# A change to a kernel

A Trainium2 kernel in raw Bass. Each change is traced through the code before it is run; then its result is given, and at the end why.

## The inputs

The reference program's inputs, by name, type and shape:

~~~text
x: float32 [16, 32, 128]
ctx_768: float32 [16, 512, 96]
L0_xattn_W_d2v: float32 [128, 96]
L0_xattn_b_d2v: float32 [128]
L0_xattn_W_img: float32 [128, 128]
L0_xattn_b_img: float32 [128]
L0_xattn_W_txt: float32 [128, 128]
L0_xattn_b_txt: float32 [128]
L0_xattn_W_att0: float32 [64, 128]
L0_xattn_b_att0: float32 [64]
L0_xattn_W_att1: float32 [64, 128]
L0_xattn_b_att1: float32 [64]
L0_xattn_W_f1: float32 [512, 256]
L0_xattn_b_f1: float32 [512]
L0_xattn_W_f2: float32 [128, 512]
L0_xattn_b_f2: float32 [128]
L0_attn_W_q: float32 [128, 128]
L0_attn_W_k: float32 [32, 128]
L0_attn_W_v: float32 [32, 128]
L0_attn_W_o: float32 [128, 128]
L0_ffn_gate_w1: float32 [128, 128]
L0_ffn_gate_b1: float32 [128]
L0_ffn_gate_w2: float32 [8, 128]
L0_ffn_gate_b2: float32 [8]
L0_ffn_W1: float32 [512, 128]
L0_ffn_b1: float32 [512]
L0_ffn_W2: float32 [128, 512]
L0_ffn_b2: float32 [128]
L0_ffn_TW1: float32 [8, 512, 128]
L0_ffn_Tb1: float32 [8, 512]
L0_ffn_TW2: float32 [8, 128, 512]
L0_ffn_Tb2: float32 [8, 128]
L1_xattn_Wq: float32 [128, 128]
L1_xattn_bq: float32 [128]
L1_xattn_Wk: float32 [96, 128]
L1_xattn_bk: float32 [128]
L1_xattn_Wv: float32 [96, 128]
L1_xattn_bv: float32 [128]
L1_xattn_Wo: float32 [128, 128]
L1_xattn_bo: float32 [128]
L1_attn_Wq: float32 [128, 128]
L1_attn_bq: float32 [128]
L1_attn_Wk: float32 [128, 128]
L1_attn_bk: float32 [128]
L1_attn_Wv: float32 [128, 128]
L1_attn_bv: float32 [128]
L1_attn_Wm: float32 [128, 128]
L1_attn_bm: float32 [128]
L1_ffn_w_freq_real: float32 [128, 128]
L1_ffn_w_freq_imag: float32 [128, 128]
L1_ffn_bias: float32 [128]
~~~

## The kernel

This version passes the check below. Parts that the changes do not touch are left out, as marked.

~~~python
import numpy as np
import concourse.bass as bass
from concourse import mybir
from contextlib import ExitStack
B, S, D = 16, 32, 128
P, DC = 512, 96
N = B * S
T = N // 128
CP = B * P
NCH = CP // 512
FF = 512
FC = FF // 128
E = 8
E1 = E + 1
H, HD = 16, 8
R = 4
LN_EPS = 1e-5
HEAD_SCALE = float(HD) ** -0.5
OFFSET = 1152.0
MAGIC = 1.5 * 2.0 ** 23 + 0x6400 + 128
ROUND = 1.5 * 2.0 ** 23
F16_TOP = 2048.0
MAX_FACTOR = 1024.0
MAX_FACTOR_PAIR = float(np.full(2, MAX_FACTOR, np.float16).view(np.float32)[0])
CLIP = 10000.0
X_COLS = {"d2v": (0, 128), "img": (128, 128), "txt": (256, 128), "att0": (384, 64),
          "att1": (448, 64), "f1": (512, 1024), "f2": (1536, 512)}
X_COUNT = [DC * D, D * D, D * D, D * 64, D * 64, 2 * D * FF, FF * D]
A_NAMES = ["q0", "k0", "v0", "o0", "gate1", "wo", "q1", "k1", "v1", "m1", "wr", "wi", "wk", "wv"]
A_COL = {n: 128 * i for i, n in enumerate(A_NAMES)}
A_WQR = 128 * len(A_NAMES)
A_G2 = A_WQR + 512
A_END = A_G2 + E
C_ID, C_COS, C_SIN = 0, 128, 192
C_HM, C_RM, C_MK0, C_MK1 = 256, 260, 264, 392
C_DC, C_DS, C_DCN, C_DSN, C_CNT = 520, 648, 776, 904, 1032
C_END = 1040
K_D2V, K_IMG, K_ATT, K_F1, K_G1, K_Z = 0, 1, 2, 3, 7, 8
K_BK, K_BV, K_BQR = 9, 10, 11
K_Q1, K_K1, K_V1 = 15, 16, 17
K_B1, K_TB1 = 18, 22
K_END = K_TB1 + FC * E
R_TXT, R_A0, R_A1, R_F2, R_BO, R_BM, R_FB, R_B2, R_G2 = (128 * i for i in range(9))
R_BQ = R_G2 + E
R_END = R_BQ + 128
Y_BANK = ((6, 7, 0), (1, 2, 3))
def perceiver(nc, x_in, ctx_in, wx_in, wa_in, w1_in, w2_in, const_in, cols_in, rows_in, out):
    f32, bf16, f16 = mybir.dt.float32, mybir.dt.bfloat16, mybir.dt.float16
    ALU, ACT, AX = mybir.AluOpType, mybir.ActivationFunctionType, mybir.AxisListType.X
    ctx = ExitStack()
    with ctx:
        def sb(name, shape, dt=f32):
            return ctx.enter_context(nc.sbuf_tensor(name, shape, dt))
        def sem(name):
            return ctx.enter_context(nc.semaphore(name))
        cx = sb("cx", [128, CP])
        yq = sb("yq", [128, CP])
        big = sb("big", [128, 2, CP])
        w1 = sb("w1", [128, E1 * FF])
        wa = sb("wa", [128, A_END])
        sa = sb("sa", [128, 2048 + B * R * 36])
        tern = sb("tern", [128, 2048], bf16)
        cst = sb("cst", [128, C_END])
        cols = sb("cols", [128, K_END])
        rows = sb("rows", [128, R_END])
        ones = sb("ones", [128, 128])
        identh = sb("identh", [128, 128], f16)
        mparts = sb("mparts", [128, 2, R, 3], f16)
# ... lines 69 to 82 left out
        mhalf = sb("mhalf", [128, T])
        sm = sb("sm", [128, 464])
        diag = sb("diag", [128, 128])
        avg = sb("avg", [128, B])
# ... lines 87 to 98 left out
        PS = ctx.enter_context(nc.psum_tensor("PS", [128, 8, 512], f32))
        kv_off = xT[:, 0:128]
        wx = sa[:, 0:2048]
        ft = mix[:, 256:512].rearrange("p (a b) -> p a b", a=2)
        kexp = sa[:, 0:2048].rearrange("p (h n) -> p h n", h=4)
# ... lines 104 to 117 left out
        khl = yq[:, :].bitcast(f16).rearrange("p (two n) -> p two n", two=2)
        kst = big[:, :, :].rearrange("p a n -> p (a n)").bitcast(f16).rearrange("p (r n) -> p r n", r=R)
        ident = cst[:, C_ID:C_ID + 128]
        hm = cst[:, C_HM:C_HM + 4]
        rm = cst[:, C_RM:C_RM + 4]
        M_V, M_G, M_SI, M_INV = 0, 20, 30, 40
        M_ABS, M_WS, M_TH, M_NTH = 50, 58, 66, 74
        M_SC = 82
        M_NMX, M_DEN, M_RD = 96, 104, 112
        M_Z4, M_RD64 = 124, 128
        M_AL, M_BE, M_ES, M_BKS, M_BQS, M_QB = 192, 193, 194, 195, 196, 200
        M_ABC = 204
        M_MX = 208
        M_HM = 224
        M_MAG, M_WA = 250, 251
        M_SAM = 256
        M_BND = 320
        M_LO, M_HI = M_BND + 6, M_BND + 7
        M_NAN = 336
        S_BANK, ST_BANK, M_BANK, O_BANK = (0, 1, 2), (3, 4), 7, (5, 6)
        def s1(i, n=1):
            return sm[:, i:i + n]
        KEYS_AFTER_ROUND = (((2, 2), (3, 3)), ((6, 2), (7, 3), (8, 4), (9, 5)))
        KEYS_IN_FF = ((10, 4), (11, 6), (12, 0), (13, 1), (14, 2), (15, 3))
        VALUES = (tuple((c, c % 4) for c in range(8)),
                  tuple((c, 4 + (c - 8) % 3) for c in range(8, 11)),
                  tuple((c, 5 + c % 2) for c in range(11, NCH)))
        LAG_T, LAG_O, ROWS_AT = 8, 13, 2
        VALUE_STEPS = [(b, r) for b in range(3) for r in range(1, R)][:len(VALUES[2])]
        P_BANK = (4, 6)
        MIX_BANK = (6, 7, 4, 5)
        def pt(i):
            return pt8[:, i % 12, :] if i % 12 < 8 else pt4[:, i % 12 - 8, :]
        def head_queries(r, h):
            return qe[0:96, r, :, 32 * h:32 * h + 32]
        def split_queries(r):
            return qs16[0:96, r, :].rearrange("p (b q) -> p b q", q=S)
        def col(i, n=1):
            return cols[:, i:i + n]
        def row(i, n=128):
            return rows[:, i:i + n]
        def A(name, p=128):
            return wa[0:p, A_COL[name]:A_COL[name] + 128]
        def TW(name):
            c, n = X_COLS[name]
            return tern[:, c:c + n]
        names = ["ld_x", "ld_ones", "ld_wx", "ld_wa", "ld_w1", "ld_w2", "ld_cst", "ld_cols", "ld_rows", "ld_tb2", "kst_done",
                 "out_done", "consts", "casts", "wabs", "ws_ps", "ln_veps", "ln_rstd", "ln_out", "gm_diag", "gm_ps",
                 "ternary", "txt_q", "txt_tp", "txt_qT", "txt_ps", "fk_tok", "fk_tp", "fkT",
                 "scale_ready", "f2_scale", "vp_ev", "ft_ok", "ctx_sums", "clip_step", "flag_ok", "nan_ok", "quant_dve", "quant_act", "quant_pool", "ctx_mm", "ctx_ev",
                 "kv_off_ps", "kv_mm", "kv_ev", "sc_ps", "sc_max", "sc_exp", "sc_tp", "sc_tev", "sc_teva", "pv_ps", "pv_read",
                 "f1_in", "f1_tp", "f1_qT", "f1_ps", "f1_ev", "f2_qd", "f2_qa", "f2_ps", "x_up", "x_tile", "x_done", "k_plain", "k_evp",
                 "xt_ps", "xt_ev", "xrep_ok", "qk_ps", "q_ev", "k_evd", "k_eva", "v_ps", "v_ev", "vones", "sa_ps", "sa_sub", "sa_exp",
                 "sa_tp", "sa_tevd", "sa_teva", "sa_pv", "sa_o", "ot_ps", "ot_ev", "wo_ps",
                 "g_ps", "g_relu", "g_x", "g_bc_ps", "z_ready", "u_ps", "u_pre", "u_act", "y_ps", "y_used",
                 "kp_ps", "kp_h", "kp_l", "vp_ps", "bound_in", "bound_ps", "scales_ok", "root_in", "root",
                 "lq_ps", "lq_ev", "lq_low", "lq_e", "lq_e2", "lq_e3", "key_ones", "ls_ps", "ls_max", "ls_parts", "split", "sum_step", "ls_rows_ps", "ls_rows", "lt_raw", "lt_clipped",
                 "lt_ps", "lt_exp", "lo_ps", "den_sum", "nan_marks", "nan_max",
                 "ft_ps", "lin_ps", "lin_ok", "fin_ps", "dve_link", "act_link", "pool_link"]
        s = {n: sem(n) for n in names}
        ld_ws = [sem(f"ld_ws{e}") for e in range(1, E1)]
        ld_ctx = [sem(f"ld_ctx{i}") for i in range(8)]
        block = ctx.enter_context(nc.Block())
        def chunk(c):
            return slice(512 * c, 512 * c + 512)
        def tile(t):
            return slice(128 * t, 128 * t + 128)
        @block.sync
        def _(sp):
            sp.dma_start(x[:, :, :], x_in.rearrange("(t p) d -> p t d", p=128)).then_inc(s["ld_x"], 16)
            sp.dma_start(cst[:, :], const_in).then_inc(s["ld_cst"], 16)
            sp.dma_start(wx, wx_in).then_inc(s["ld_wx"], 16)
            sp.dma_start(cols[:, :], cols_in).then_inc(s["ld_cols"], 16)
            w = CP // 8
            sp.dma_start(cx[DC:DC + 1, :], ctx_in[DC:DC + 1, :]).then_inc(s["ld_ones"], 16)
            for i in range(8):
                sp.dma_start(cx[0:DC, i * w:(i + 1) * w], ctx_in[0:DC, i * w:(i + 1) * w]).then_inc(ld_ctx[i], 16)
            sp.dma_start(rows[:, :], rows_in[:, 0:R_END]).then_inc(s["ld_rows"], 16)
            sp.dma_start(wa[:, :], wa_in).then_inc(s["ld_wa"], 16)
            sp.dma_start(w1[:, 0:FF], w1_in[:, 0:FF]).then_inc(s["ld_w1"], 16)
            sp.wait_ge(s["f2_ps"], 1)
            sp.dma_start(tb2, rows_in[:, R_END:R_END + E * D]).then_inc(s["ld_tb2"], 16)
            sp.wait_ge(s["pv_ps"], 2 * T)
            sp.wait_ge(s["kp_h"], NCH)
            sp.wait_ge(s["kp_l"], NCH)
            for r in range(R):
                for part in range(3):
                    sp.dma_start(kst[32 * part:32 * part + 32, r, :],
                                 khl[32 * r:32 * r + 32, part % 2, :]).then_inc(s["kst_done"], 16)
            sp.wait_ge(s["kst_done"], 3 * R * 16)
            sp.dma_start(w2, w2_in.rearrange("p (c e d) -> p c e d", c=FC, e=E1)).then_inc(s["ld_w2"], 16)
            sp.wait_ge(s["sa_pv"], 1)
            for e in range(1, E1):
                sp.dma_start(w1[:, e * FF:(e + 1) * FF], w1_in[:, e * FF:(e + 1) * FF]).then_inc(ld_ws[e - 1], 16)
            for t in range(T):
                sp.wait_ge(s["x_done"], t + 1)
                sp.dma_start(out[128 * t:128 * t + 128, :], x[:, t, :]).then_inc(s["out_done"], 16)
            sp.wait_ge(s["out_done"], 16 * T)
        @block.gpsimd
        def _(pool):
            links = [0]
            def link(ins):
                links[0] += 1
                ins.then_inc(s["pool_link"], 1)
                pool.wait_ge(s["pool_link"], links[0])
            def rstd_of(n):
                pool.wait_ge(s["ln_veps"], n + 1)
                pool.tensor_tensor(rstd[:, :], veps[:, :], mhalf[:, :], ALU.pow).then_inc(s["ln_rstd"], 1)
            pool.memset(mhalf[:, :], -0.5)
            link(pool.memset(sm[:, :], 0.0))
            pool.memset(s1(M_MAG), MAGIC)
            pool.memset(s1(M_QB + 2), 0.5)
            pool.memset(noff[:, :], -OFFSET)
            pool.memset(ones[:, :], 1.0).then_inc(s["consts"], 1)
            rstd_of(0)
            pool.wait_ge(s["ld_cst"], 16)
            pool.tensor_copy(identb[:, :], ident)
            pool.tensor_copy(identh[:, :], ident)
            pool.tensor_copy(maskb[:, :, :], cst[:, C_MK0:C_MK0 + 256].rearrange("p (a b) -> p a b", a=2))\
                .then_inc(s["casts"], 1)
            def quantise(layer, src, pn):
                pool.wait_ge(s["scale_ready"], layer + 1)
                for c in range(1, NCH, 4):
                    pool.tensor_scalar(yq[0:pn, chunk(c)], src[0:pn, chunk(c)], sm[0:pn, M_INV + layer:M_INV + layer + 1],
                                       MAGIC, ALU.mult, ALU.add).then_inc(s["quant_pool"], 1)
            def last_keys_head(k):
                pool.wait_ge(s["k_plain"], k + 1)
                pool.tensor_scalar(kexp[:, 3, :], mix[:, :], hm[:, 3:4], 1.0, ALU.mult, ALU.mult).then_inc(s["k_evp"], 1)
            def value_ones(k):
                for b in range(B):
                    last = pool.tensor_copy(vexp[:, b, :, 32:36], rm.unsqueeze(1).broadcast_to([128, R, 4]))
                last.then_inc(s["vones"], 1)
            quantise(0, cx, DC)
            quantise(1, big[:, 0, :], 128)
            quantise(2, big[:, 0, :], 128)
            pool.wait_ge(s["root_in"], 1)
            pool.tensor_tensor(s1(M_QB + 1), s1(M_QB), s1(M_QB + 2), ALU.pow).then_inc(s["root"], 1)
            value_ones(0)
            rstd_of(1)
            last_keys_head(0)
            pool.wait_ge(s["pv_ps"], 2 * T)
            pool.wait_ge(s["k_evp"], 1)
            link(pool.memset(big[96:99, 0, :], MAX_FACTOR_PAIR))
            rstd_of(2)
            pool.wait_ge(s["ln_rstd"], 3)
            pool.memset(big[96:99, 1, :], MAX_FACTOR_PAIR).then_inc(s["key_ones"], 1)
            pool.wait_ge(s["key_ones"], 1)
            pool.wait_ge(s["u_ps"], FC)
            value_ones(1)
            rstd_of(3)
            for r in range(R):
                pool.wait_ge(s["lq_low"], r + 1)
                pool.tensor_scalar(head_queries(r, 3), split_queries(r), hm[0:96, 3:4], 1.0, ALU.mult, ALU.mult)\
                    .then_inc(s["lq_e3"], 1)
            rstd_of(4)
            last_keys_head(1)
            rstd_of(5)
        @block.scalar
        def _(act):
            links = [0]
            def link(ins):
                links[0] += 1
                ins.then_inc(s["act_link"], 1)
                act.wait_ge(s["act_link"], links[0])
            def affine(o, i, scale=1.0, bias=0.0, func=ACT.Identity, **kw):
                return nc.scalar.activation(o, i, func, bias=bias, scale=scale, **kw)
            act.wait_ge(s["ld_wx"], 16)
            act.wait_ge(s["consts"], 1)
            for n, (c, w) in enumerate(X_COLS.values()):
                last = nc.scalar.activation(big[:, 0, c:c + w], wx[:, c:c + w], ACT.Abs, accum_out=s1(M_ABS + n))
            last.then_inc(s["wabs"], 1)
            def quantise(layer, src, pn):
                act.wait_ge(s["scale_ready"], layer + 1)
                for c in range(3, NCH, 4):
                    affine(yq[0:pn, chunk(c)], src[0:pn, chunk(c)], scale=sm[0:pn, M_INV + layer:M_INV + layer + 1],
                           bias=sm[0:pn, M_MAG:M_MAG + 1]).then_inc(s["quant_act"], 1)
            def ctx_evacuate(layer, bias, with_sum=False):
                for c in range(NCH):
                    act.wait_ge(s["ctx_mm"], NCH * layer + c + 1)
                    kw = {"accum_out": avg[:, c:c + 1]} if with_sum else {}
                    affine(big[:, 0, chunk(c)], PS[:, c % 4, :], scale=s1(M_SC + layer), bias=bias, **kw)\
                        .then_inc(s["ctx_ev"], 1)
            act.wait_ge(s["ld_ones"], 16)
            for b in range(B):
                act.wait_ge(ld_ctx[b // 2], 16)
                last = affine(big[0:DC + 1, 1, chunk(b)], cx[0:DC + 1, chunk(b)], accum_out=csum[0:DC + 1, b:b + 1])
            last.then_inc(s["ctx_sums"], 1)
            quantise(0, cx, DC)
            act.wait_ge(s["ld_cols"], 16)
            ctx_evacuate(0, col(K_D2V))
            act.wait_ge(s["ld_wa"], 16)
            nc.scalar.activation(mix[:, 0:128], A("wk"), ACT.Abs)
            nc.scalar.activation(mix[:, 128:256].rearrange("p (r n) -> p r n", r=R),
                                 wa[:, A_WQR:A_WQR + 512].rearrange("p (r n) -> p r n", r=R)[:, :, 0:32],
                                 ACT.Square).then_inc(s["bound_in"], 1)
            act.wait_ge(s["ft_ps"], 1)
            nc.scalar.copy(ft[:, 0, :], PS[:, 4, 0:128])
            affine(ft[:, 1, :], PS[:, 4, 128:256], scale=-1.0).then_inc(s["ft_ok"], 1)
            act.wait_ge(s["txt_tp"], 1)
            nc.scalar.copy(qT[:, :], PS[:, 6, 0:256].bitcast(bf16)).then_inc(s["txt_qT"], 1)
            quantise(1, big[:, 0, :], 128)
            ctx_evacuate(1, col(K_IMG), True)
            act.wait_ge(s["lin_ps"], 1)
            nc.scalar.copy(lin[:, :], PS[:, 6, 384:512]).then_inc(s["lin_ok"], 1)
            quantise(2, big[:, 0, :], 128)
            ctx_evacuate(2, col(K_ATT))
            def key_high(c, bank):
                act.wait_ge(s["kp_ps"], c + 1)
                affine(khl[:, 0, chunk(c)], PS[:, bank, :], scale=s1(M_AL)).then_inc(s["kp_h"], 1)
            act.wait_ge(s["scales_ok"], 1)
            for j in range(2):
                act.wait_ge(s["fk_tp"], j + 1)
                affine(xT[:, :], PS[:, 7, :], scale=float(D) ** -0.5).then_inc(s["fkT"], 1)
                for t in range(T):
# ... lines 332 to 334 left out
                    nc.scalar.activation(work[:, t, :], PS[:, t, :], ACT.Exp, bias=s1(M_NMX + t),
                                         accum_out=s1(M_DEN + t)).then_inc(s["sc_exp"], 1)
                for t in range(1, T, 2):
                    act.wait_ge(s["sc_tp"], T * j + t + 1)
# ... lines 339 to 353 left out
            for c, bank in KEYS_IN_FF[2:]:
                key_high(c, bank)
            def context_values(part, step=None):
                for c, bank in VALUES[part] if step is None else VALUES[part][step:step + 1]:
                    act.wait_ge(s["vp_ps"], c + 1)
                    nc.scalar.copy(cx[:, chunk(c)], PS[:, bank, :]).then_inc(s["vp_ev"], 1)
            context_values(0)
            def rows_to_features(n):
                act.wait_ge(s["xt_ps"], n)
                nc.scalar.copy(xT[:, :], PS[:, 7, :]).then_inc(s["xt_ev"], 1)
            def self_attention(k):
                act.wait_ge(s["qk_ps"], 2 * k + 1)
                affine(qTs[:, :], PS[:, 4, :], bias=col(K_Q1) if k else 0.0).then_inc(s["q_ev"], 1)
                act.wait_ge(s["k_plain"], k + 1)
                affine(kexp[:, 2, :], mix[:, :], scale=hm[:, 2:3]).then_inc(s["k_eva"], 1)
                def values(half):
                    act.wait_ge(s["v_ps"], 2 * k + half + 1)
                    b0 = 8 * (1 - half)
                    src = PS[:, 4 + b0 // 4:6 + b0 // 4, :].rearrange("p a (b r c) -> p (a b) r c", b=4, r=R)
                    for h in range(4):
                        affine(vexp[:, b0:b0 + 8, :, 8 * h:8 * h + 8], src[:, :, :, 8 * h:8 * h + 8],
                               scale=rm[:, h:h + 1]).then_inc(s["v_ev"], 1)
# ... lines 376 to 385 left out
                act.wait_ge(s["ot_ps"], k + 1)
                affine(xT[:, :], PS[:, 6, :], bias=col(K_V1) if k else 0.0).then_inc(s["ot_ev"], 1)
            rows_to_features(1)
            self_attention(0)
# ... lines 390 to 423 left out
        def _(dve):
            V = nc.vector
            links = [0]
            def link(ins):
                links[0] += 1
                ins.then_inc(s["dve_link"], 1)
                dve.wait_ge(s["dve_link"], links[0])
            def layer_norm(n, out_tile, done=None, product=None, stats=True):
                for t in range(T if stats else 0):
                    if product is not None:
                        ps_sem, k = product
                        dve.wait_ge(ps_sem, T * k + t + 1)
                        V.tensor_tensor(x[:, t, :], x[:, t, :], PS[:, t, 0:128], ALU.add).then_inc(s["x_tile"], 1)
                        n_tiles[0] += 1
                        if t:
                            dve.wait_ge(s["x_tile"], n_tiles[0] - 1)
                            V.bn_stats(bn[:, t - 1, :], x[:, t - 1, :])
                        if t == T - 1:
                            dve.wait_ge(s["x_tile"], n_tiles[0])
                            last = V.bn_stats(bn[:, t, :], x[:, t, :])
                    else:
                        last = V.bn_stats(bn[:, t, :], x[:, t, :])
                if stats:
                    link(last)
                for t in range(T):
                    last = V.bn_aggr(mv[:, t, :], bn[:, t, :])
                link(last)
                V.tensor_scalar(veps[:, :], mv[:, :, 1], LN_EPS, None, ALU.add).then_inc(s["ln_veps"], 1)
                dve.wait_ge(s["ln_rstd"], n + 1)
                for t in range(T):
                    last = V.tensor_scalar(out_tile[:, t, :], x[:, t, :], mv[:, t, 0:1], rstd[:, t:t + 1],
                                           ALU.subtract, ALU.mult)
                    if done is not None:
                        last.then_inc(done, 1)
                if done is None:
                    link(last)
            n_gmax, n_tiles = [0], [0]
            def maximum_of(i):
                n_gmax[0] += 1
                dve.wait_ge(s["gm_ps"], n_gmax[0])
                link(V.tensor_reduce(s1(M_G + i), PS[:, 7, 0:128], AX, ALU.max))
            def scales_of(i, ws):
                link(V.tensor_scalar(s1(M_SI + i), s1(M_G + i), 1e-8, 1.0 / 127.0, ALU.max, ALU.mult))
                V.tensor_tensor(s1(M_SC + i), s1(ws), s1(M_SI + i), ALU.mult)
                return V.reciprocal(s1(M_INV + i), s1(M_SI + i))
            def global_scale(i, ncols, ws, meanwhile=None):
                if ncols > 1:
                    link(V.tensor_reduce(s1(M_V + 18), s1(M_V, ncols), AX, ALU.max))
                v = s1(M_V + 18) if ncols > 1 else s1(M_V)
                V.tensor_scalar(diag[:, :], ident, v, None, ALU.mult).then_inc(s["gm_diag"], 1)
                if meanwhile is not None:
                    meanwhile()
                maximum_of(i)
                return scales_of(i, ws)
            dve.wait_ge(s["ld_x"], 16)
            dve.wait_ge(s["consts"], 1)
            layer_norm(0, xn)
            link(V.tensor_reduce(s1(M_V), xn[:, :, :].rearrange("p t d -> p (t d)"), AX, ALU.max,
                                 apply_absolute_value=True))
            dve.wait_ge(s["ld_cst"], 16)
            V.tensor_scalar(diag[:, :], ident, s1(M_V), None, ALU.mult).then_inc(s["gm_diag"], 1)
            def ctx_maxima(i0, i1):
                for i in range(i0, i1):
                    w = CP // 8
                    dve.wait_ge(ld_ctx[i], 16)
                    last = V.tensor_reduce(sm[0:DC, M_V + i:M_V + i + 1], cx[0:DC, i * w:(i + 1) * w], AX, ALU.max,
                                           apply_absolute_value=True)
                return last
            def ternary_of(which):
                for n, (c, w) in enumerate(X_COLS.values()):
                    if n in which:
                        last = V.tensor_scalar(tern[:, c:c + w], wx[:, c:c + w], s1(M_NTH + n), None, ALU.is_lt)
                link(last)
                for n, (c, w) in enumerate(X_COLS.values()):
                    if n in which:
                        V.scalar_tensor_tensor(tern[:, c:c + w], wx[:, c:c + w], s1(M_TH + n), tern[:, c:c + w],
                                               ALU.is_gt, ALU.subtract).then_inc(s["ternary"], 1)
            dve.wait_ge(s["gm_diag"], 1)
            link(V.memset(s1(M_V, 16), 0.0))
            ctx_maxima(0, 2)
            maximum_of(3)
            link(ctx_maxima(2, 8))
            def weight_scales():
                dve.wait_ge(s["ws_ps"], 1)
                link(V.tensor_tensor(s1(M_WS, 7), PS[:, 6, 0:7], cst[:, C_CNT:C_CNT + 7], ALU.mult))
                link(V.tensor_scalar(s1(M_WS, 7), s1(M_WS, 7), 1e-5, None, ALU.max))
                V.tensor_scalar(s1(M_TH, 7), s1(M_WS, 7), 0.5, None, ALU.mult)
                V.tensor_copy(sm[0:64, M_WA:M_WA + 1], sm[0:64, M_WS + 3:M_WS + 4])
                V.tensor_copy(sm[64:128, M_WA:M_WA + 1], sm[64:128, M_WS + 4:M_WS + 5])
                link(V.tensor_scalar(s1(M_NTH, 7), s1(M_WS, 7), -0.5, None, ALU.mult))
                ternary_of((0,))
            for layer in range(3):
                src, pn = (cx, DC) if layer == 0 else (big[:, 0, :], 128)
                if layer:
                    for c in range(NCH):
                        dve.wait_ge(s["ctx_ev"], NCH * (layer - 1) + c + 1)
                        last = V.tensor_reduce(s1(M_V + c), big[:, 0, chunk(c)], AX, ALU.max, apply_absolute_value=True)
                    link(last)
                last = global_scale(layer, 8 if layer == 0 else NCH, (M_WS, M_WS + 1, M_WA)[layer],
                                    weight_scales if layer == 0 else None)
                last.then_inc(s["scale_ready"], 1)
                dve.wait_ge(s["scale_ready"], layer + 1)
                for c in range(0, NCH, 2):
                    V.tensor_scalar(yq[0:pn, chunk(c)], src[0:pn, chunk(c)], sm[0:pn, M_INV + layer:M_INV + layer + 1],
                                    MAGIC, ALU.mult, ALU.add).then_inc(s["quant_dve"], 1)
                if layer == 0:
                    link(scales_of(3, M_WS + 2))
                    link(V.tensor_scalar(tmp[:, :, :], xn[:, :, :], s1(M_INV + 3), ROUND, ALU.mult, ALU.add))
                    V.tensor_scalar(qb[:, :, :], tmp[:, :, :], ROUND, None, ALU.subtract).then_inc(s["txt_q"], 1)
                    ternary_of((1, 2, 3, 4))
                elif layer == 1:
                    dve.wait_ge(s["kv_off_ps"], 1)
                    dve.wait_ge(s["ft_ok"], 1)
                    V.tensor_copy(kv_off, PS[:, 4, 256:384])
                    dve.wait_ge(s["txt_ps"], 1)
                    dve.wait_ge(s["ld_rows"], 16)
                    V.scalar_tensor_tensor(fused[:, :, :], PS[:, 5, :].rearrange("p (t d) -> p t d", t=T), s1(M_SC + 3),
                                           row(R_TXT).unsqueeze(1).broadcast_to([128, T, D]), ALU.mult, ALU.add)
            def bound_step(n):
                if n == 0:
                    V.tensor_reduce(s1(M_BND), PS[:, 6, 0:128], AX, ALU.max)
                    V.tensor_reduce(s1(M_BND + 1), PS[:, 6, 128:256], AX, ALU.max)
                    V.tensor_scalar(s1(M_BND + 3), s1(M_G), 1.0, None, ALU.max)
                    link(V.tensor_reduce(s1(M_BND + 2), row(R_BQ), AX, ALU.max, apply_absolute_value=True))
                elif n == 1:
                    V.tensor_tensor(s1(M_BND + 4), s1(M_BND), s1(M_BND + 3), ALU.mult)
                    V.tensor_scalar(s1(M_QB), s1(M_BND + 1), float(D), None, ALU.mult).then_inc(s["root_in"], 1)
                    V.tensor_scalar(meanv[:, :], PS[:, 6, 256:256 + B], 1.0 / P, None, ALU.mult)
                elif n == 2:
                    dve.wait_ge(s["root"], 1)
                    link(V.tensor_tensor(s1(M_BND + 5), s1(M_QB + 1), s1(M_BND + 2), ALU.add))
                    link(V.tensor_scalar(s1(M_BND + 4, 2), s1(M_BND + 4, 2), 1e-30, 1.0 / F16_TOP, ALU.max, ALU.mult))
                elif n == 3:
                    V.reciprocal(s1(M_AL, 2), s1(M_BND + 4, 2))
# ... lines 558 to 568 left out
            dve.wait_ge(s["lin_ok"], 1)
            dve.wait_ge(s["ld_cols"], 16)
            for c in range(NCH):
                dve.wait_ge(s["kv_mm"], c + 1)
                V.tensor_tensor(big[:, 1, chunk(c)].rearrange("p (k n) -> p k n", k=4),
                                PS[:, 4 + c % 2, :].rearrange("p (k n) -> p k n", k=4),
                                kv_off.unsqueeze(1).broadcast_to([128, 4, 128]), ALU.add).then_inc(s["kv_ev"], 1)
                if c % 2:
                    bound_step(c // 2)
            def key_low(c, bank):
                dve.wait_ge(s["kp_h"], c + 1)
                V.scalar_tensor_tensor(khl[:, 1, chunk(c)], PS[:, bank, :], s1(M_AL), khl[:, 0, chunk(c)],
                                       ALU.mult, ALU.subtract).then_inc(s["kp_l"], 1)
            for j in range(2):
                if j:
                    V.memset(tmp[:, :, 0:64], 0.0)
                else:
                    V.memset(tmp[:, :, 64:128], 0.0)
                V.tensor_tensor(tmp[:, :, 64 * j:64 * j + 64], fused[:, :, 0:64], fused[:, :, 64:128], ALU.add)\
# ... lines 588 to 591 left out
                for t in range(T):
                    dve.wait_ge(s["sc_ps"], T * j + t + 1)
                    V.tensor_reduce(s1(M_NMX + t), PS[:, t, :], AX, ALU.max, negate=True).then_inc(s["sc_max"], 1)
                dve.wait_ge(s["fk_tok"], j + 1)
                V.scalar_tensor_tensor(fused[:, :, :], row(R_A0 + 128 * j).unsqueeze(1).broadcast_to([128, T, D]), 0.1,
# ... lines 597 to 625 left out
            link(last)
            global_scale(6, FC, M_WS + 6).then_inc(s["f2_scale"], 1)
            dve.wait_ge(s["f2_scale"], 1)
            for fc in (0, 2):
# ... lines 630 to 680 left out
            def add_bias(r):
                link(V.tensor_tensor(x[:, :, :], x[:, :, :], row(r).unsqueeze(1).broadcast_to([128, T, D]), ALU.add))
# ... lines 683 to 707 left out
            add_bias(R_B2)
            dve.wait_ge(s["ld_tb2"], 16)
            for e in range(E):
                for t in range(T):
# ... lines 712 to 747 left out
            def clip(i):
                sc = PS[:, S_BANK[i % 3], :]
                V.tensor_copy(mix[:, :], sc).then_inc(s["clip_step"], 1)
                dve.wait_ge(s["clip_step"], 3 * i + 1)
                V.tensor_tensor(mix[:, :], mix[:, :], mix[:, :], ALU.not_equal).then_inc(s["clip_step"], 1)
                dve.wait_ge(s["clip_step"], 3 * i + 2)
                V.tensor_reduce(s1(M_NAN + 64 + i), mix[:, :], AX, ALU.max)
                V.tensor_scalar(sc, sc, s1(M_LO), s1(M_HI), ALU.max, ALU.min).then_inc(s["clip_step"], 1)
                dve.wait_ge(s["clip_step"], 3 * i + 3)
            def clip_transposed(i):
                dve.wait_ge(s["lt_raw"], i + 1)
                sc = PS[:, ST_BANK[i % 2], :]
                V.tensor_scalar(sc, sc, s1(M_LO), s1(M_HI), ALU.max, ALU.min).then_inc(s["lt_clipped"], 1)
            def split_maximum(b, n):
                k = b % 2
# ... lines 763 to 791 left out
            def sum_denominators(g):
                dve.wait_ge(s["lo_ps"], 2 * g + 2)
                V.tensor_reduce(s1(M_NAN + g), PS[:, O_BANK[g % 2], 256:512], AX, ALU.add).then_inc(s["den_sum"], 1)
# ... lines 795 to 827 left out
            dve.wait_ge(s["nan_marks"], 1)
            V.tensor_reduce(s1(M_V), s1(M_NAN, 128), AX, ALU.max).then_inc(s["nan_max"], 1)
            sum_heads(g, 2)
            dve.wait_ge(s["nan_max"], 1)
            V.tensor_scalar(diag[:, :], ident, s1(M_V), None, ALU.mult).then_inc(s["gm_diag"], 1)
            sum_heads(g, 3)
            sum_heads(g, 4)
            dve.wait_ge(s["gm_ps"], n_gmax[0] + 1)
            V.tensor_reduce(s1(M_V + 1), PS[:, 7, 0:128], AX, ALU.max).then_inc(s["nan_max"], 1)
            sum_heads(g, 5)
            dve.wait_ge(s["nan_max"], 2)
# ... lines 839 to 856 left out
        def _(pe):
            def mm(o, lhsT, rhs, start=True, stop=True, **kw):
                return nc.tensor.matmul(o, lhsT, rhs, start=start, stop=stop, **kw)
            n_gmax = [0]
            def spread_max():
                n_gmax[0] += 1
                pe.wait_ge(s["gm_diag"], n_gmax[0])
                mm(PS[:, 7, 0:128], ones[:, :], diag[:, :]).then_inc(s["gm_ps"], 1)
            def transpose_rows(bank, src, idm, f=None):
                for t in range(T):
                    o = PS[:, bank, tile(t)] if f is None else PS[:, bank, 0:256].bitcast(bf16)[:, tile(t)]
                    last = nc.tensor.transpose(o, src[:, t, :], idm)
                return last
            pe.wait_ge(s["consts"], 1)
            spread_max()
            pe.wait_ge(s["wabs"], 1)
            mm(PS[:, 6, 0:7], ones[:, :], s1(M_ABS, 7)).then_inc(s["ws_ps"], 1)
            def quantised(layer, c):
                if c % 2 == 0:
                    pe.wait_ge(s["quant_dve"], 8 * layer + c // 2 + 1)
                elif c % 4 == 1:
                    pe.wait_ge(s["quant_pool"], 4 * layer + c // 4 + 1)
                else:
                    pe.wait_ge(s["quant_act"], 4 * layer + c // 4 + 1)
            cosm, sinm = cst[:, C_DC:C_DC + 128], cst[:, C_DS:C_DS + 128]
            cosn, nsinn = cst[:, C_DCN:C_DCN + 128], cst[:, C_DSN:C_DSN + 128]
            att = tern[:, 384:512]
            noff4 = noff[:, :].unsqueeze(1).broadcast_to([128, 4, 128])
            for layer in range(3):
                w = (TW("d2v")[0:DC, :], TW("img"), att)[layer]
                pn = DC if layer == 0 else 128
                if layer == 1:
                    pe.wait_ge(s["ld_wa"], 16)
                    mm(PS[:, 4, 0:128], A("wr"), cosm, stop=False)
                    mm(PS[:, 4, 0:128], A("wi"), sinm, start=False)
                    mm(PS[:, 4, 128:256], A("wi"), cosn, stop=False)
                    mm(PS[:, 4, 128:256], A("wr"), nsinn, start=False).then_inc(s["ft_ps"], 1)
                    pe.wait_ge(s["casts"], 1)
                    pe.wait_ge(s["txt_q"], 1)
                    transpose_rows(6, qb, identb[:, :], 1).then_inc(s["txt_tp"], 1)
                spread_max()
                if layer == 1:
                    pe.wait_ge(s["txt_qT"], 1)
                    for t in range(T):
                        last = mm(PS[:, 5, tile(t)], qT[:, tile(t)], TW("txt"))
                    last.then_inc(s["txt_ps"], 1)
                    mm(PS[:, 4, 256:384], noff[:, :], att).then_inc(s["kv_off_ps"], 1)
                    pe.wait_ge(s["bound_in"], 1)
                    pe.wait_ge(s["ctx_sums"], 1)
                    mm(PS[:, 6, 0:128], ones[:, :], mix[:, 0:128])
                    mm(PS[:, 6, 128:256], ones[:, :], mix[:, 128:256])
                    mm(PS[:, 6, 256:256 + B], A("wv", DC + 1), csum[0:DC + 1, :]).then_inc(s["bound_ps"], 1)
                if layer == 2:
                    pe.wait_ge(s["ft_ok"], 1)
                    mm(PS[:, 6, 384:512], ft[:, 0, :], cosn, stop=False)
                    mm(PS[:, 6, 384:512], ft[:, 1, :], sinm, start=False).then_inc(s["lin_ps"], 1)
                pe.wait_ge(s["ternary"], 5 if layer else 1)
                for c in range(NCH):
                    quantised(layer, c)
                    if NCH * layer + c >= 4:
                        pe.wait_ge(s["ctx_ev"], NCH * layer + c - 3)
                    mm(PS[:, c % 4, :], w, y16[0:pn, chunk(c)], stop=False)
                    mm(PS[:, c % 4, :], w, noff4[0:pn], start=False).then_inc(s["ctx_mm"], 1)
                    if layer == 2:
                        if c >= 2:
# ... lines 922 to 926 left out
            def keys(c, bank):
                mm(PS[:, bank, :], wk, cx[0:DC + 1, chunk(c)]).then_inc(s["kp_ps"], 1)
            for j in range(2):
                pe.wait_ge(s["fk_tok"], j + 1)
                transpose_rows(7, tmp, ident).then_inc(s["fk_tp"], 1)
                pe.wait_ge(s["fkT"], j + 1)
                pe.wait_ge(s["ctx_ev"], 3 * NCH)
                pe.wait_ge(s["kv_ev"], NCH)
                for t in range(T):
                    if j:
                        pe.wait_ge(s["kp_l"], t + 1)
                    for b in range(4):
                        c = 128 * t + 32 * b
                        last = mm(PS[32 * b:32 * b + 32, t, :], xT[:, c:c + 32], big[:, 0, chunk(4 * t + b)])
                    last.then_inc(s["sc_ps"], 1)
                def transposed(t):
                    pe.wait_ge(s["sc_exp"], T * j + t + 1)
                    if t >= 2:
                        if t % 2:
                            pe.wait_ge(s["sc_teva"], 2 * j + 1)
                        else:
                            pe.wait_ge(s["sc_tev"], 2 * j + 1)
                    for k in range(4):
                        last = nc.tensor.transpose(PS[:, 4 + t % 2, tile(k)], work[:, t, tile(k)], ident)
                    last.then_inc(s["sc_tp"], 1)
                def mixed(t):
                    if t % 2:
                        pe.wait_ge(s["sc_teva"], 2 * j + t // 2 + 1)
                    else:
                        pe.wait_ge(s["sc_tev"], 2 * j + t // 2 + 1)
                    for k in range(4):
                        for b in range(4):
                            c = 512 * (4 * t + b) + 128 * k + 64 * j
                            last = mm(PS[32 * b:32 * b + 32, MIX_BANK[t], 0:128],
                                      wt[:, t, 128 * k + 32 * b:128 * k + 32 * b + 32],
                                      big[:, 1, c:c + 64].unsqueeze(1).broadcast_to([128, 2, 64]),
                                      start=(k == 0), stop=(k == 3))
                    last.then_inc(s["pv_ps"], 1)
# ... lines 965 to 985 left out
            for fc in range(FC):
                pe.wait_ge(s["kp_l"], 6 if fc < 2 else 5 + fc)
                mm(PS[:, fc, :], TW("f1")[:, 128 * fc:128 * fc + 128], qT[:, :], stop=False)
                mm(PS[:, fc, :], TW("f1")[:, FF + 128 * fc:FF + 128 * fc + 128], avg_rows, start=False)\
# ... lines 990 to 1005 left out
            last.then_inc(s["f2_ps"], 1)
            def context_values(part, step=None):
                for n, (c, bank) in enumerate(VALUES[part] if step is None else VALUES[part][step:step + 1]):
                    n += step or 0
                    if part == 0 and c < 4:
                        pe.wait_ge(s["kp_l"], 13 + c)
                    elif n >= (4, 3, 2)[part]:
                        pe.wait_ge(s["vp_ev"], c - (3, 2, 1)[part])
                    for k in range(4):
                        a = 512 * c + 128 * k
                        last = mm(PS[:, bank, tile(k)], cx[0:DC + 1, a:a + 128], wv)
                    last.then_inc(s["vp_ps"], 1)
            context_values(0)
            def rows_to_features(n, src):
                for t in range(T):
                    pe.wait_ge(s["ln_out"], T * (n - 1) + t + 1)
                    last = nc.tensor.transpose(PS[:, 7, tile(t)], src[:, t, :], ident)
                last.then_inc(s["xt_ps"], 1)
            def self_attention(k):
# ... lines 1025 to 1027 left out
                mm(PS[:, 5, :], A(kk), xT[:, :]).then_inc(s["qk_ps"], 1)
                def values(half):
                    for b in range(8 * (1 - half), 8 * (2 - half)):
                        last = mm(PS[:, 4 + b // 4, tile(b % 4)],
                                  xrep[:, tile(b)], A(v))
                    last.then_inc(s["v_ps"], 1)
# ... lines 1034 to 1071 left out
                pe.wait_ge(s["sa_o"], k + 1)
                transpose_rows(6, tmp, ident).then_inc(s["ot_ps"], 1)
                pe.wait_ge(s["ot_ev"], k + 1)
                for t in range(T):
# ... lines 1076 to 1082 left out
            def hidden(fc, e):
                return mm(PS[:, 2 + fc, :], w1[:, FF * e + 128 * fc:FF * e + 128 * fc + 128],
                          zz[:, e - 1, :] if e else xT[:, :], start=(e == 0), stop=(e == E))
            pe.wait_ge(s["ld_w1"], 16)
            pe.wait_ge(s["vp_ev"], len(VALUES[0]) + len(VALUES[1]))
            hidden(0, 0)
            hidden(1, 0)
            pe.wait_ge(s["g_x"], 1)
            mm(PS[:, 1, 0:128], ones[:, :], mix[:, 0:128]).then_inc(s["g_bc_ps"], 1)
            hidden(2, 0)
            hidden(3, 0)
            for fc in range(FC):
# ... lines 1095 to 1099 left out
                last.then_inc(s["u_ps"], 1)
            pe.wait_ge(s["ld_w2"], 16)
            for t in range(T):
                if t >= 2:
# ... lines 1104 to 1117 left out
            def scores(i):
                b, r = i // R, i % R
                if i >= 3:
                    pe.wait_ge(s["ls_max"], i - 2)
                if b == 0:
                    pe.wait_ge(s["lq_ev"], r + 1)
                    pe.wait_ge(s["lq_e"], 2 * r + 2)
                    pe.wait_ge(s["lq_e2"], r + 1)
                    pe.wait_ge(s["lq_e3"], r + 1)
                mm(PS[:, S_BANK[i % 3], :], qe[0:96, r, b, :], kst[0:96, r, chunk(b)]).then_inc(s["ls_ps"], 1)
            def maxima_rows(b):
                pe.wait_ge(s["ls_parts"], b + 1)
                if b >= 1:
                    pe.wait_ge(s["ls_rows"], b)
                for r in range(R):
                    last = mm(PS[96:99, M_BANK, tile(r)], mparts[:, b % 2, r, :], identh[:, :])
                last.then_inc(s["ls_rows_ps"], 1)
# ... lines 1135 to 1139 left out
                def products(p0, p1, start):
                    for k in range(4):
                        last = mm(PS[:, ST_BANK[i % 2], tile(k)], kst[p0:p1, r, 512 * b + 128 * k:512 * b + 128 * k + 128],
                                  qe[p0:p1, r, b, :], start=start and k == 0, skip_group_check=True)
                    return last
# ... lines 1145 to 1150 left out
            def outputs(b, k):
# ... lines 1152 to 1168 left out
                if k == 3:
                    last.then_inc(s["lo_ps"], 1)
            pe.wait_ge(s["kst_done"], 3 * R * 16)
            pe.wait_ge(s["key_ones"], 1)
            for n in range(R * B + LAG_O):
# ... lines 1174 to 1212 left out
def _pad(a, rows=128):
    z = np.zeros((rows, a.shape[1]), np.float32)
    z[:a.shape[0]] = a
    return z
def kernel(**inputs):
# ... lines 1218 to 1223 left out
    def rep_heads(w):
        return np.repeat(w.reshape(R, 1, HD, D), 4, axis=1).reshape(D, D).T
    wx = np.concatenate([_pad(v[X + "W_d2v"].T), v[X + "W_img"].T, v[X + "W_txt"].T, v[X + "W_att0"].T,
                         v[X + "W_att1"].T, v[X + "W_f1"].T[:128], v[X + "W_f1"].T[128:]]
                        + [v[X + "W_f2"].T[128 * c:128 * c + 128] for c in range(FC)], axis=1)
    wqr = np.tile(v[X1 + "Wq"].reshape(D, R, 1, 32), (1, 1, 4, 1)).reshape(D, 512)
# ... lines 1230 to 1240 left out
    cols = np.concatenate([c1(v[X + "b_d2v"]), c1(v[X + "b_img"]),
                           c1(np.concatenate([v[X + "b_att0"], v[X + "b_att1"]])), c1(v[X + "b_f1"]),
                           c1(v[F0 + "gate_b1"]), np.zeros((128, 3), np.float32),
                           c1(np.tile(v[X1 + "bq"].reshape(R, 1, 32), (1, 4, 1)).reshape(512)),
# ... lines 1245 to 1250 left out
    arrays = {
        "x_in": v["x"].reshape(N, D), "ctx_in": np.concatenate([v["ctx_768"].reshape(CP, DC).T, np.ones((1, CP), np.float32)]), "wx_in": wx, "wa_in": wa,
        "w1_in": w1, "w2_in": w2, "const_in": _constants(), "cols_in": cols, "rows_in": np.tile(row[None], (128, 1)),
# ... lines 1254 to 1256 left out
    args = [nc.dram_tensor(k, a.shape, _mybir.dt.float32, kind="ExternalInput").ap() for k, a in arrays.items()]
    args.append(nc.dram_tensor("out", (N, D), _mybir.dt.float32, kind="ExternalOutput").ap())
# ... lines 1259 to 1261 left out
~~~

## The check

Each version is built for the chip and then run in the instruction-level simulator with its race detector on. The run must end, and the outputs must be finite and agree with the reference within bounds. A version can fail by a data race, a semaphore race, a deadlock, NaN or inf, wrong values, a read of memory that it has not written, or a refusal by the build. The simulator fills memory that was never written with NaN and refuses most reads of bytes that still belong to an earlier tile.

## Change 1, to the kernel above

~~~diff
--- before.py
+++ after.py
@@ -25,6 +25,7 @@
 CLIP = 10000.0
 X_COLS = {"d2v": (0, 128), "img": (128, 128), "txt": (256, 128), "att0": (384, 64),
           "att1": (448, 64), "f1": (512, 1024), "f2": (1536, 512)}
+X_FF = 512
 X_COUNT = [DC * D, D * D, D * D, D * 64, D * 64, 2 * D * FF, FF * D]
 A_NAMES = ["q0", "k0", "v0", "o0", "gate1", "wo", "q1", "k1", "v1", "m1", "wr", "wi", "wk", "wv"]
 A_COL = {n: 128 * i for i, n in enumerate(A_NAMES)}
@@ -161,7 +162,7 @@
         def TW(name):
             c, n = X_COLS[name]
             return tern[:, c:c + n]
-        names = ["ld_x", "ld_ones", "ld_wx", "ld_wa", "ld_w1", "ld_w2", "ld_cst", "ld_cols", "ld_rows", "ld_tb2", "kst_done",
+        names = ["ld_x", "ld_id", "ld_cnt", "ld_wf", "wabs_f", "ws_f_ps", "ld_ones", "ld_wx", "ld_wa", "ld_w1", "ld_w2", "ld_cst", "ld_cols", "ld_rows", "ld_tb2", "kst_done",
                  "out_done", "consts", "casts", "wabs", "ws_ps", "ln_veps", "ln_rstd", "ln_out", "gm_diag", "gm_ps",
                  "ternary", "txt_q", "txt_tp", "txt_qT", "txt_ps", "fk_tok", "fk_tp", "fkT",
                  "scale_ready", "f2_scale", "vp_ev", "ft_ok", "ctx_sums", "clip_step", "flag_ok", "nan_ok", "quant_dve", "quant_act", "quant_pool", "ctx_mm", "ctx_ev",
@@ -185,13 +186,16 @@
         @block.sync
         def _(sp):
             sp.dma_start(x[:, :, :], x_in.rearrange("(t p) d -> p t d", p=128)).then_inc(s["ld_x"], 16)
-            sp.dma_start(cst[:, :], const_in).then_inc(s["ld_cst"], 16)
-            sp.dma_start(wx, wx_in).then_inc(s["ld_wx"], 16)
-            sp.dma_start(cols[:, :], cols_in).then_inc(s["ld_cols"], 16)
+            sp.dma_start(ident, const_in[:, C_ID:C_ID + 128]).then_inc(s["ld_id"], 16)
+            sp.dma_start(cst[:, C_CNT:C_END], const_in[:, C_CNT:C_END]).then_inc(s["ld_cnt"], 16)
+            sp.dma_start(wx[:, 0:X_FF], wx_in[:, 0:X_FF]).then_inc(s["ld_wx"], 16)
             w = CP // 8
             sp.dma_start(cx[DC:DC + 1, :], ctx_in[DC:DC + 1, :]).then_inc(s["ld_ones"], 16)
             for i in range(8):
                 sp.dma_start(cx[0:DC, i * w:(i + 1) * w], ctx_in[0:DC, i * w:(i + 1) * w]).then_inc(ld_ctx[i], 16)
+            sp.dma_start(cols[:, :], cols_in).then_inc(s["ld_cols"], 16)
+            sp.dma_start(wx[:, X_FF:2048], wx_in[:, X_FF:2048]).then_inc(s["ld_wf"], 16)
+            sp.dma_start(cst[:, 128:C_CNT], const_in[:, 128:C_CNT]).then_inc(s["ld_cst"], 16)
             sp.dma_start(rows[:, :], rows_in[:, 0:R_END]).then_inc(s["ld_rows"], 16)
             sp.dma_start(wa[:, :], wa_in).then_inc(s["ld_wa"], 16)
             sp.dma_start(w1[:, 0:FF], w1_in[:, 0:FF]).then_inc(s["ld_w1"], 16)
@@ -283,9 +287,11 @@
                 return nc.scalar.activation(o, i, func, bias=bias, scale=scale, **kw)
             act.wait_ge(s["ld_wx"], 16)
             act.wait_ge(s["consts"], 1)
-            for n, (c, w) in enumerate(X_COLS.values()):
-                last = nc.scalar.activation(big[:, 0, c:c + w], wx[:, c:c + w], ACT.Abs, accum_out=s1(M_ABS + n))
-            last.then_inc(s["wabs"], 1)
+            def weight_sums(n0, n1):
+                for n, (c, w) in list(enumerate(X_COLS.values()))[n0:n1]:
+                    last = nc.scalar.activation(big[:, 1, c:c + w], wx[:, c:c + w], ACT.Abs, accum_out=s1(M_ABS + n))
+                last.then_inc(s["wabs"], 1)
+            weight_sums(0, 5)
             def quantise(layer, src, pn):
                 act.wait_ge(s["scale_ready"], layer + 1)
                 for c in range(3, NCH, 4):
@@ -305,6 +311,9 @@
             quantise(0, cx, DC)
             act.wait_ge(s["ld_cols"], 16)
             ctx_evacuate(0, col(K_D2V))
+            act.wait_ge(s["ld_wf"], 16)
+            act.wait_ge(s["ctx_sums"], 1)
+            weight_sums(5, 7)
             act.wait_ge(s["ld_wa"], 16)
             nc.scalar.activation(mix[:, 0:128], A("wk"), ACT.Abs)
             nc.scalar.activation(mix[:, 128:256].rearrange("p (r n) -> p r n", r=R),
@@ -480,7 +489,7 @@
             layer_norm(0, xn)
             link(V.tensor_reduce(s1(M_V), xn[:, :, :].rearrange("p t d -> p (t d)"), AX, ALU.max,
                                  apply_absolute_value=True))
-            dve.wait_ge(s["ld_cst"], 16)
+            dve.wait_ge(s["ld_id"], 16)
             V.tensor_scalar(diag[:, :], ident, s1(M_V), None, ALU.mult).then_inc(s["gm_diag"], 1)
             def ctx_maxima(i0, i1):
                 for i in range(i0, i1):
@@ -503,14 +512,20 @@
             ctx_maxima(0, 2)
             maximum_of(3)
             link(ctx_maxima(2, 8))
-            def weight_scales():
-                dve.wait_ge(s["ws_ps"], 1)
-                link(V.tensor_tensor(s1(M_WS, 7), PS[:, 6, 0:7], cst[:, C_CNT:C_CNT + 7], ALU.mult))
-                link(V.tensor_scalar(s1(M_WS, 7), s1(M_WS, 7), 1e-5, None, ALU.max))
-                V.tensor_scalar(s1(M_TH, 7), s1(M_WS, 7), 0.5, None, ALU.mult)
-                V.tensor_copy(sm[0:64, M_WA:M_WA + 1], sm[0:64, M_WS + 3:M_WS + 4])
-                V.tensor_copy(sm[64:128, M_WA:M_WA + 1], sm[64:128, M_WS + 4:M_WS + 5])
-                link(V.tensor_scalar(s1(M_NTH, 7), s1(M_WS, 7), -0.5, None, ALU.mult))
+            def weight_scales(part):
+                n0, n = ((0, 5), (5, 2))[part]
+                dve.wait_ge(s["ws_ps"], part + 1)
+                link(V.tensor_tensor(s1(M_WS + n0, n), PS[:, 6, 280 * part:280 * part + n], cst[:, C_CNT + n0:C_CNT + n0 + n],
+                                     ALU.mult))
+                link(V.tensor_scalar(s1(M_WS + n0, n), s1(M_WS + n0, n), 1e-5, None, ALU.max))
+                V.tensor_scalar(s1(M_TH + n0, n), s1(M_WS + n0, n), 0.5, None, ALU.mult)
+                if part == 0:
+                    V.tensor_copy(sm[0:64, M_WA:M_WA + 1], sm[0:64, M_WS + 3:M_WS + 4])
+                    V.tensor_copy(sm[64:128, M_WA:M_WA + 1], sm[64:128, M_WS + 4:M_WS + 5])
+                link(V.tensor_scalar(s1(M_NTH + n0, n), s1(M_WS + n0, n), -0.5, None, ALU.mult))
+            def weights_of_layer_0():
+                dve.wait_ge(s["ld_cnt"], 16)
+                weight_scales(0)
                 ternary_of((0,))
             for layer in range(3):
                 src, pn = (cx, DC) if layer == 0 else (big[:, 0, :], 128)
@@ -520,18 +535,20 @@
                         last = V.tensor_reduce(s1(M_V + c), big[:, 0, chunk(c)], AX, ALU.max, apply_absolute_value=True)
                     link(last)
                 last = global_scale(layer, 8 if layer == 0 else NCH, (M_WS, M_WS + 1, M_WA)[layer],
-                                    weight_scales if layer == 0 else None)
+                                    weights_of_layer_0 if layer == 0 else None)
                 last.then_inc(s["scale_ready"], 1)
                 dve.wait_ge(s["scale_ready"], layer + 1)
                 for c in range(0, NCH, 2):
                     V.tensor_scalar(yq[0:pn, chunk(c)], src[0:pn, chunk(c)], sm[0:pn, M_INV + layer:M_INV + layer + 1],
                                     MAGIC, ALU.mult, ALU.add).then_inc(s["quant_dve"], 1)
                 if layer == 0:
+                    dve.wait_ge(s["ld_cst"], 16)
                     link(scales_of(3, M_WS + 2))
                     link(V.tensor_scalar(tmp[:, :, :], xn[:, :, :], s1(M_INV + 3), ROUND, ALU.mult, ALU.add))
                     V.tensor_scalar(qb[:, :, :], tmp[:, :, :], ROUND, None, ALU.subtract).then_inc(s["txt_q"], 1)
                     ternary_of((1, 2, 3, 4))
                 elif layer == 1:
+                    weight_scales(1)
                     dve.wait_ge(s["kv_off_ps"], 1)
                     dve.wait_ge(s["ft_ok"], 1)
                     V.tensor_copy(kv_off, PS[:, 4, 256:384])
@@ -870,7 +887,7 @@
             pe.wait_ge(s["consts"], 1)
             spread_max()
             pe.wait_ge(s["wabs"], 1)
-            mm(PS[:, 6, 0:7], ones[:, :], s1(M_ABS, 7)).then_inc(s["ws_ps"], 1)
+            mm(PS[:, 6, 0:5], ones[:, :], s1(M_ABS, 5)).then_inc(s["ws_ps"], 1)
             def quantised(layer, c):
                 if c % 2 == 0:
                     pe.wait_ge(s["quant_dve"], 8 * layer + c // 2 + 1)
@@ -887,6 +904,7 @@
                 pn = DC if layer == 0 else 128
                 if layer == 1:
                     pe.wait_ge(s["ld_wa"], 16)
+                    pe.wait_ge(s["ld_cst"], 16)
                     mm(PS[:, 4, 0:128], A("wr"), cosm, stop=False)
                     mm(PS[:, 4, 0:128], A("wi"), sinm, start=False)
                     mm(PS[:, 4, 128:256], A("wi"), cosn, stop=False)
@@ -903,6 +921,8 @@
                     mm(PS[:, 4, 256:384], noff[:, :], att).then_inc(s["kv_off_ps"], 1)
                     pe.wait_ge(s["bound_in"], 1)
                     pe.wait_ge(s["ctx_sums"], 1)
+                    pe.wait_ge(s["wabs"], 2)
+                    mm(PS[:, 6, 280:282], ones[:, :], s1(M_ABS + 5, 2)).then_inc(s["ws_ps"], 1)
                     mm(PS[:, 6, 0:128], ones[:, :], mix[:, 0:128])
                     mm(PS[:, 6, 128:256], ones[:, :], mix[:, 128:256])
                     mm(PS[:, 6, 256:256 + B], A("wv", DC + 1), csum[0:DC + 1, :]).then_inc(s["bound_ps"], 1)
~~~

### Trace

1. The diff, hunk by hunk.
- `X_FF = 512` splits `wx` columns into 0:512 and 512:2048.
- `names` gains `ld_id`, `ld_cnt`, `ld_wf`, `wabs_f`, `ws_f_ps`.
- SP: `cst` is loaded in three DMAs (`ident` on `ld_id`, `C_CNT:C_END` on `ld_cnt`, 128:1032 on `ld_cst`), and `wx` in two (`ld_wx`, `ld_wf`). `cols` moves behind the context loads.
- ScalarE: `weight_sums(0, 5)` writes `big[:, 1, 0:512]`, and `weight_sums(5, 7)` later writes `big[:, 1, 512:2048]`. Before, the scratch was `big[:, 0, ...]`.
- VectorE: the wait before `diag` becomes `ld_id`; `weight_scales(part)` reads `PS[:, 6, 280 * part:...]`; waits on `ld_cnt` and `ld_cst` are added.
- TensorE: the first sums matmul shrinks to 5 columns; a wait on `ld_cst` is added; a second one goes to `PS[:, 6, 280:282]`.

2. Names and DMA ranges. `ld_id`, `ld_cnt` and `ld_wf` each receive one +16 and are waited at 16. `wabs_f` and `ws_f_ps` have no use in the printed lines. `cst` columns 0:128, 128:1032 and 1032:1040 cover 0:1040 without overlap. `wx` 0:512 and 512:2048 cover all 2048 columns. The first five `X_COLS` entries end at 448 + 64 = 512; entry 5 covers 512:1536 and entry 6 covers 1536:2048. Coverage is complete.

3. Deadlock around the second sums. ScalarE: `ctx_evacuate(0, ...)`, wait `ld_wf`, `weight_sums(5, 7)` raising `wabs` to 2, then `bound_in`, `ft_ok`, `txt_qT`, then `quantise(1, ...)`. TensorE in layer 1 issues `ft_ps`, `txt_tp` and `spread_max()`, then waits `txt_qT`, `bound_in`, `ctx_sums` and `wabs` >= 2. ScalarE reaches all of those without needing anything TensorE does after that point. VectorE reaches `weight_scales(1)` after its layer 1 quantisation and waits `ws_ps` >= 2, which TensorE issues before its layer 1 context matmuls. No cycle appears.

4. ScalarE scratch, first part. Is `big[:, 1, 0:512]` free of another unordered write? `weight_sums(0, 5)` writes columns 0:128, 128:256, 256:384, 384:448 and 448:512 on 128 partitions of `big[:, 1, :]`. The increment is only `last.then_inc(s["wabs"], 1)`.

The next ScalarE instructions are `act.wait_ge(s["ld_ones"], 16)`, then for b = 0 `act.wait_ge(ld_ctx[0], 16)` and `affine(big[0:DC + 1, 1, chunk(b)], ...)`. With b = 0, `chunk(0)` is 0:512 and the partitions are 0:97. That covers the bytes just written. Both waits count DMAs that SP issues without waiting on ScalarE, so neither says anything about the Abs activations. ScalarE never waits on `wabs`.

Before the change the Abs scratch was row 0 of `big`, and the next writer of row 0 was `ctx_evacuate(0, ...)` behind `ctx_mm`, which TensorE issues after `pe.wait_ge(s["wabs"], 1)`. That order is gone for row 1.

5. Does the code treat same-engine write-after-write as needing a wait? VectorE uses `link(V.memset(s1(M_V, 16), 0.0))` before `ctx_maxima` rewrites those columns, and GpSimd uses `link(pool.memset(sm[:, :], 0.0))` before `pool.memset(s1(M_MAG), MAGIC)`. The new code itself has `act.wait_ge(s["ctx_sums"], 1)`, a ScalarE wait on ScalarE's own increment, before the second Abs group writes row 1. The Trainium skill's VectorE page says the pipeline flush is not a data-visibility fence and reports a ScalarE accumulator read stale by the following instruction; its ScalarE page does not say outright how two writes are ordered. The first group, b = 0, thus has an overwrite that no semaphore orders. Later chunks, b = 1 to 15, lie at 512 and above and do not touch it.

6. Second part of the scratch. `weight_sums(5, 7)` writes columns 512:2048 of row 1 after `ctx_sums`, so chunks 1 to 3 of the sums are complete. The next printed writers of row 1 are the `kv_ev` additions in layer 2. They lie behind `weight_scales(1)`, hence behind `ws_ps` 2 and `wabs` 2. Ordered.

7. Bank 6, second sums. TensorE issues `mm(PS[:, 6, 280:282], ...).then_inc(s["ws_ps"], 1)` and directly after it `mm(PS[:, 6, 0:128], ...)`, `mm(PS[:, 6, 128:256], ...)` and `mm(PS[:, 6, 256:256 + B], ...)`, columns 256:272. No wait stands between them.

VectorE, on `ws_ps` >= 2, reads `PS[:, 6, 280:282]`. The columns are disjoint, but the bank and all four quadrants are the same. The Trainium skill's PSUM page states that two engines on one bank and quadrant collide even at disjoint columns, and that guarding is by bank. Does something delay the read past `bound_ps`? VectorE has waited only `ws_ps`; `bound_ps` is not waited in the new lines before the read. In layer 2 `mm(PS[:, 6, 384:512], ...)` may overlap the read as well, and so may ScalarE's copy into `lin`. Nothing orders them: a bank conflict, possible whenever VectorE has already finished quantising layer 1.

8. Bank 6, first sums. `ws_ps` 1 is read at columns 0:5 in layer 0. The layer 1 transposes into bank 6 wait `txt_q`, which VectorE issues after `weight_scales(0)`. Closed.

9. Identity on GpSimd. `pool.wait_ge(s["ld_cst"], 16)` still precedes `pool.tensor_copy(identb[:, :], ident)` and the `identh` copy, but the bytes of `ident` now arrive under `ld_id`. The earlier `rstd_of(0)` waits `ln_veps` 1, which VectorE raises before its `ld_id` wait. So no wait on `ld_id` itself stands before this read. The Trainium skill's DMA page says completion is not FIFO per issuing engine, but also that each SDMA engine's increment lands after its earlier writes; both loads are issued by SP over 128 partitions, so `ld_cst` at 16 covers the `ld_id` load too. `ld_id` was issued far earlier, and the order rests on the later load's `ld_cst`.

10. Other readers. TensorE reads `cosm` behind its new `ld_cst` wait. VectorE reads `C_CNT` behind `ld_cnt`, and part 1 follows on the same engine. `wx` 512:2048 is loaded before `wabs` 2, hence before the later thresholds. `_constants` and the later lines that use `hm` and the masks are partly left out, and nothing rests on them.

11. Weighing. Values look right on ordinary timing: the overwritten scratch is never read, and the sums go through `accum_out`. What remains are accesses that nothing orders. The ScalarE overwrite of `big[:, 1, 0:512]` comes earliest and is unordered on every schedule; the bank 6 overlap follows. All are of one kind, so the forecast is a data race.

Verdict before the run: it fails with a data race (chance of passing: 5 in 100).

### Result

The version failed with a data race.

~~~text
RaceCondition: Single-core race (core 0)
WRITE(big) without proper synchronization with prior op WRITE(big) which is Activation instruction #1, but this WRITE is only synchronized with Activation instructions through #0.
Prior Instruction I-206 : ACT Activation wait:S[consts]>=1 out=[dt.float32@big_set+8192:[[16384, 128], [1, 128]], dt.float32@sm_set+50:[[464, 128], [1, 1]]] in=[dt.float32@sa_set:[[4352, 128], [1, 128]], 0, 1, 0] func=ActivationFunctionType.Abs 
Current Instruction I-213 : ACT Activation wait:S[ld_ctx0]>=16 out=[dt.float32@big_set+8192:[[16384, 97], [1, 512]], dt.float32@csum_set:[[16, 97], [1, 1]]] in=[dt.float32@cx_set:[[8192, 97], [1, 512]], 0, 1, 0] func=ActivationFunctionType.Identity 
~~~

## Trying a fix

Step 4 found it: I-206 is the 128-column Abs write and I-213 the 97-partition, 512-column `chunk(0)` write, both at `big_set+8192`, with only `ld_ctx0` awaited. ScalarE must await `wabs`. The unguarded bank 6 read of step 7 gets `bound_ps`; the `ident` read of step 9 gets a wait on `ld_id` of its own.

~~~diff
--- before.py
+++ after.py
@@ -235,4 +235,5 @@
             pool.memset(ones[:, :], 1.0).then_inc(s["consts"], 1)
             rstd_of(0)
+            pool.wait_ge(s["ld_id"], 16)
             pool.wait_ge(s["ld_cst"], 16)
             pool.tensor_copy(identb[:, :], ident)
@@ -305,4 +306,5 @@
                         .then_inc(s["ctx_ev"], 1)
             act.wait_ge(s["ld_ones"], 16)
+            act.wait_ge(s["wabs"], 1)
             for b in range(B):
                 act.wait_ge(ld_ctx[b // 2], 16)
@@ -549,4 +551,5 @@
                     ternary_of((1, 2, 3, 4))
                 elif layer == 1:
+                    dve.wait_ge(s["bound_ps"], 1)
                     weight_scales(1)
                     dve.wait_ge(s["kv_off_ps"], 1)
~~~

The fifth Abs raises `wabs`, so waiting for 1 orders all five before the context sums. `ld_id` covers both identity copies. `bound_ps` follows the last of the four bank 6 matmuls, and the next one lies behind VectorE's layer 2 `gm_diag`. None of the awaited increments needs its waiter to advance, so no cycle appears. No count or memory total changes. A reader in a left-out line remains the main risk; a pass is likely. Chance of passing: 87 in 100.

The patched version passed the check.

The run confirms that `wabs` clears the reported pair; the patched version was not run on a chip. The patch cures the fault and keeps the whole change. ScalarE gives up starting its context sums before the Abs group completes, and VectorE waits for three more matmuls. "ScalarE must await `wabs`" is too strong: the first group could keep row 0 of `big`. The `ld_id` and `bound_ps` waits were not tested alone, so neither is proven necessary.

## Why change 1 failed

The rule comes from the message: a ScalarE write over an earlier ScalarE write must be synchronized with it. In the passing kernel the scratch was row 0, whose next writer, `ctx_evacuate(0, ...)`, waits for `ctx_mm`, which TensorE raises after its wait on `wabs`.

Harm on a chip from this pair is unclear: the Abs output is discarded scratch, and later `kv_ev` additions rewrite the row.

The trace in hindsight. Step 4 decided it, naming the pair that the message prints. Its sentence "That covers the bytes just written" is too wide: the Abs activations write 128 partitions and the sums overwrite only the first 97. One claim of step 7 is false, as said below.

Step 7's second fault, the read of `PS[:, 6, 280:282]` beside later bank 6 matmuls, was not reported by the failing run. The patched version makes VectorE wait for `bound_ps` before that read, and the last of these matmuls raises it; matmuls complete in program order. Step 7 was wrong that nothing orders the layer 2 write to columns 384:512 or ScalarE's copy into `lin` against that read: TensorE issues the write after layer 2's `spread_max()`, which waits for a `gm_diag` that VectorE raises only after the read, and the copy waits for `lin_ps`.

Step 9's GpSimd read of `ident` was not reported either. The patched version puts a wait on `ld_id` before it, so the order no longer rests on the later load's `ld_cst`.

To carry over. When a scratch output moves to another buffer row, find the next writer of those bytes, on the same engine too, and the semaphore wait that orders it. When a reader is released by a matmul, check which later matmuls still write that PSUM bank.
